# Start of the kernel reordered: split load semaphores, one scratch pair moved to other tiles, weight preparation moved forward, and the common start gate removed

A Trainium2 kernel in raw Bass, reviewed for correctness before it was run.

## The reference

~~~python
import numpy as np
import jax
import jax.numpy as jnp
def _softmax(x, axis=-1):
    return jax.nn.softmax(x, axis=axis)
def _gelu(x):
    return jax.nn.gelu(x, approximate=True)
def _silu(x):
    return jax.nn.silu(x)
def _sigmoid(x):
    return jax.nn.sigmoid(x)
def _layernorm(x, axis=-1, eps=1e-05):
    m = jnp.mean(x, axis=axis, keepdims=True)
    v = jnp.var(x, axis=axis, keepdims=True)
    return (x - m) / jnp.sqrt(v + eps)
def _scatter_add(tgt, idx, src, axis=0):
    return tgt.at[idx].add(src)
def _segment_sum(src, seg, n):
    return jax.ops.segment_sum(src, seg, n)
kernel_name = 'mk_gnn_resnorm_d2_gnn_r8_81a827'
def setup_inputs(seed: int=0):
    np.random.seed(seed)
    _w = jnp.asarray
    def _rec_inputs():
        import jax
        import jax.numpy as jnp
        _gk = jax.random.key(seed)
        x = -0.000202 + 1 * jax.random.normal(jax.random.fold_in(_gk, 1), (6250, 128), jnp.float32)
        src = jax.random.randint(jax.random.fold_in(_gk, 2), (100000,), 0, 6250, jnp.int32)
        dst = jax.random.randint(jax.random.fold_in(_gk, 3), (100000,), 0, 6250, jnp.int32)
        _o = jnp.argsort(dst, stable=True)
        src = src[_o]
        dst = dst[_o]
        edge_attr_128 = -8.62073e-06 + 0.999901 * jax.random.normal(jax.random.fold_in(_gk, 12), (100000, 128), jnp.float32)
        edge_type_100 = jax.random.randint(jax.random.fold_in(_gk, 14), (100000,), 0, 100, jnp.int32)
        return (x, src, dst, edge_attr_128, edge_type_100)
    x, src, dst, edge_attr_128, edge_type_100 = _rec_inputs()
    def _L0_gnn_setup():
        import jax, jax.numpy as jnp
        import numpy as np
        N_NODES, N_EDGES = (6250, 31250)
        IN_FEAT, OUT_FEAT, NUM_RELS, NUM_HEADS = (128, 128, 100, 4)
        key = jax.random.key(seed)
        ks = jax.random.split(key, 7)
        h = jax.random.normal(ks[0], (N_NODES, OUT_FEAT), dtype=jnp.float32)
        e = jax.random.normal(ks[1], (N_EDGES, IN_FEAT), dtype=jnp.float32)
        fc_w = jax.random.normal(ks[2], (NUM_HEADS * OUT_FEAT, IN_FEAT), dtype=jnp.float32) * 0.05
        attn = jax.random.normal(ks[3], (NUM_RELS, NUM_HEADS, OUT_FEAT), dtype=jnp.float32) * 0.05
        rel = jax.random.randint(ks[4], (N_EDGES,), 0, NUM_RELS, dtype=jnp.int64)
        src = jax.random.randint(ks[5], (N_EDGES,), 0, N_NODES, dtype=jnp.int64)
        dst = jax.random.randint(ks[6], (N_EDGES,), 0, N_NODES, dtype=jnp.int64)
        return {'h': h, 'e': e, 'fc_w': fc_w, 'attn': attn, 'rel': rel, 'src': src, 'dst': dst}
    _L0_gnn_all = _L0_gnn_setup()
    _L0_gnn_in = {k: v for k, v in _L0_gnn_all.items() if k in ('fc_w', 'attn')}
    del _L0_gnn_all
    def _L1_gnn_setup():
        import jax, jax.numpy as jnp
        import numpy as np
        N_NODES = 6250
        N_EDGES = 200000
        D = 128
        NEG_SLOPE = 0.01
        key = jax.random.key(seed)
        ks = jax.random.split(key, 8)
        features = jax.random.normal(ks[0], (N_NODES, D), dtype=jnp.float32)
        edge_index = jax.random.randint(ks[1], (2, N_EDGES), 0, N_NODES, dtype=jnp.int64)
        W = jax.random.normal(ks[2], (D, D), dtype=jnp.float32) * (1.0 / np.sqrt(D))
        b = jax.random.normal(ks[3], (D,), dtype=jnp.float32) * 0.01
        a1_w = jax.random.normal(ks[4], (D,), dtype=jnp.float32) * (1.0 / np.sqrt(D))
        a1_b = jax.random.normal(ks[5], (1,), dtype=jnp.float32) * 0.01
        a2_w = jax.random.normal(ks[6], (D,), dtype=jnp.float32) * (1.0 / np.sqrt(D))
        a2_b = jax.random.normal(ks[7], (1,), dtype=jnp.float32) * 0.01
        return {'features': features, 'edge_index': edge_index, 'W': W, 'b': b, 'a1_w': a1_w, 'a1_b': a1_b, 'a2_w': a2_w, 'a2_b': a2_b}
    _L1_gnn_all = _L1_gnn_setup()
    _L1_gnn_in = {k: v for k, v in _L1_gnn_all.items() if k in ('W', 'b', 'a1_w', 'a1_b', 'a2_w', 'a2_b')}
    del _L1_gnn_all
    return {'x': x, 'src': src, 'dst': dst, 'edge_attr_128': edge_attr_128, 'edge_type_100': edge_type_100, 'L0_gnn_fc_w': _L0_gnn_in['fc_w'], 'L0_gnn_attn': _L0_gnn_in['attn'], 'L1_gnn_W': _L1_gnn_in['W'], 'L1_gnn_b': _L1_gnn_in['b'], 'L1_gnn_a1_w': _L1_gnn_in['a1_w'], 'L1_gnn_a1_b': _L1_gnn_in['a1_b'], 'L1_gnn_a2_w': _L1_gnn_in['a2_w'], 'L1_gnn_a2_b': _L1_gnn_in['a2_b']}
def reference(x, src, dst, edge_attr_128, edge_type_100, L0_gnn_fc_w, L0_gnn_attn, L1_gnn_W, L1_gnn_b, L1_gnn_a1_w, L1_gnn_a1_b, L1_gnn_a2_w, L1_gnn_a2_b):
    import jax
    import jax.numpy as jnp
    def _L0_gnn_ref(h, e, fc_w, attn, rel, src, dst):
        import jax, jax.numpy as jnp
        import numpy as np
        N_NODES, N_EDGES = (6250, 31250)
        IN_FEAT, OUT_FEAT, NUM_RELS, NUM_HEADS = (128, 128, 100, 4)
        num_heads, out_feat = (attn.shape[1], attn.shape[2])
        f = (e @ fc_w.T).reshape(-1, num_heads, out_feat)
        w = attn[rel]
        feat = jnp.sum(jax.nn.leaky_relu(w * f, negative_slope=0.2), axis=1)
        msg = h[src] + feat
        return jax.ops.segment_sum(msg, dst, num_segments=h.shape[0])
    def _L1_gnn_ref(features, edge_index, W, b, a1_w, a1_b, a2_w, a2_b):
        import jax, jax.numpy as jnp
        import numpy as np
        N_NODES = 6250
        N_EDGES = 200000
        D = 128
        NEG_SLOPE = 0.01
        n = features.shape[0]
        h = features @ W.T + b
        s1 = h @ a1_w + a1_b[0]
        s2 = h @ a2_w + a2_b[0]
        src = edge_index[0]
        dst = edge_index[1]
        e = s1[src] + s2[dst]
        e = jnp.where(e >= 0, e, NEG_SLOPE * e)
        m = jax.ops.segment_max(e, src, num_segments=n)
        ex = jnp.exp(e - m[src])
        denom = jax.ops.segment_sum(ex, src, num_segments=n)
        att = ex / denom[src]
        out = jax.ops.segment_sum(att[:, None] * h[dst], src, num_segments=n)
        return out
    edge_index = jnp.stack([src, dst])
    x = _layernorm(x + _L0_gnn_ref(x, edge_attr_128, L0_gnn_fc_w, L0_gnn_attn, edge_type_100, src, dst), axis=-1)
    x = _layernorm(x + _L1_gnn_ref(x, edge_index, L1_gnn_W, L1_gnn_b, L1_gnn_a1_w, L1_gnn_a1_b, L1_gnn_a2_w, L1_gnn_a2_b), axis=-1)
    return x
_drawn_inputs = setup_inputs
def setup_inputs(seed=0):
    import zlib
    import numpy as np
    out = dict(_drawn_inputs(seed))
    spreads = {}
    factors = {'L1_gnn_b': 5.977}
    for name, (base, spread) in spreads.items():
        noise = np.random.default_rng([zlib.crc32(name.encode()), seed]).standard_normal(out[name].shape)
        drawn = base * np.exp(spread * noise) if base else spread * noise
        out[name] = jnp.asarray(drawn.astype(out[name].dtype))
    for name, factor in factors.items():
        out[name] = (out[name] * factor).astype(out[name].dtype)
    return out
~~~

## The kernel before

This version passed the check below.

Parts that the change does not touch are left out, as marked.

~~~python
from contextlib import ExitStack
import concourse.bass as bass
from concourse import mybir
ALU = mybir.AluOpType
ACT = mybir.ActivationFunctionType
AX = mybir.AxisListType
F32 = mybir.dt.float32
BF16 = mybir.dt.bfloat16
I32 = mybir.dt.int32
U16 = mybir.dt.uint16
F16 = mybir.dt.float16
P = 128
N = 6250
E = 100000
NP = P * -(-N // P)
BN = 122
BMUL, BSHIFT = 2149, 18
NS = -(-N // BN)
NX = NS * BN
NLAST = N - (NS - 1) * BN
PMAIN = 112
CHUNKS = [(q, min(q + 8, NS)) for q in range(0, NS, 8)]
HC = 4
HCHUNKS = NS // HC
TG = 4
GE = TG * P
G0 = 4 * -(-E // (4 * GE))
EP = G0 * GE
T0 = G0 * TG
HALF = T0 // 2
# ... lines 31 to 33 left out
W = 64
NREL, NH = 100, 4
D4 = NH * P
SLOTS = 4
S1 = 8
LAG = 5
AHEAD = 5
D1 = 4
HROW = P + 2
HX = P + 3
OROW = P + 1
BIG = 1.0e30
SLOPE0, SLOPE1, EPS = 0.2, 0.01, 1e-5
J = 32
PARTS3 = 3
RSLOTS = 4
RLAG = 3
CH = -(-T1 // P)
TS = CH * P * P
TRASH = 2 * TS
MAX_PASSES = max(-(-NP // W), GE // J)
PASS_IN = 16 * TG * G0 // SLOTS
PASS_SC = 16 * G0 // SLOTS
PAIR_BITS = 10
def build(nc, x, x_t, e, src_pg, dst_pg, dst_g, rel_g, fcT, attn, WT, Wn, b, a1, a1b, a2, a2b, out):
    with ExitStack() as ctx:
        def sb(name, shape, dt=F32):
            return ctx.enter_context(nc.sbuf_tensor(name, shape, dt))
        def sem(name):
            return ctx.enter_context(nc.semaphore(name))
        def sems(name, n):
            return [sem(f"{name}{i}") for i in range(n)]
        base_dram = nc.dram_tensor("base_dram", (2, G0), I32).ap()
        table = nc.dram_tensor("sorted_edges", (TRASH + NS * J, 1), F32).ap()
        h_dram = nc.dram_tensor("h_rows", (NX, HROW), F32).ap()
        loc_dram = nc.dram_tensor("sorted_sources", (TS // GE, GE), BF16).ap()
# ... lines 70 to 171 left out
        dst_win = tmp[0:G0 // 2, 0:2 * GE].rearrange("p (j k) -> p j k", j=2)
        bk_i, t_a, t_b, pos_i = [tmp[:, 2 * GE + j * T0:2 * GE + (j + 1) * T0] for j in range(4)]
        cc, cum = [accT[0:NS, 2 * GE + j * T0:2 * GE + (j + 1) * T0] for j in (4, 5)]
        w_flat = w_sb[:, :, :, :].rearrange("p a b k -> p (a b k)")
        tab = w_flat[:, 0:2 * CH * P].rearrange("p (s k) -> p s k", s=2)
        tab_sum = e_sb[:, :, :, :].rearrange("p s u k -> p (s u k)")[:, 0:CH * P]
        src_i, dst_i = [w_flat[:, j * T0:(j + 1) * T0].bitcast(I32) for j in range(2)]
        mT = accT[:, 0:SLOTS * GE // 2].bitcast(BF16).rearrange("p (s k) -> p s k", s=SLOTS)
        pen = accT[:, S1 * GE // 2:S1 * GE // 2 + SLOTS * GE].rearrange("p (s k) -> p s k", s=SLOTS)
        hg_all = room[:, 0:S1 * TG * HROW].rearrange("p (s u k) -> p s u k", s=S1, u=TG)
        hg = [hg_all[:, k, :, :] for k in range(S1)]
# ... lines 183 to 186 left out
        loc_i = y_high[:, 0:CH * P].bitcast(I32)
        loc_b = hs[:, :, :].rearrange("p a k -> p (a k)")[:, GE:GE + CH * P // 2].bitcast(BF16)
        loc_row = z[:, 1, :, :].rearrange("p a k -> p (a k)").bitcast(BF16).rearrange("p (s k) -> p s k", s=RSLOTS)
        at_f, at_r = z_flat[0:NREL, 0:D4], z_flat[0:NREL, D4:2 * D4]
        pos = [y_flat[:, 0:T0], z_flat[:, 0:T0]]
        hs_flat = hs[:, :, :].rearrange("p a k -> p (a k)")
        spots = [f.rearrange("p (u k) -> p u k", u=TG)
                 for f in (z_flat[:, 0:GE], z_flat[:, GE:2 * GE], w_flat[:, GE:2 * GE], hs_flat[:, GE:2 * GE])]
        junk = hs[:, :, :].rearrange("p a k -> p (a k)")[:, 0:GE]
        sd = y_flat[:, 0:CH * P].bitcast(I32)
        ssf = y_high[:, 0:CH * P]
        s1_rest = accT[:, 0:G1]
        both = z_flat[:, 0:CH * P].bitcast(I32)
        msg_flat = msg[:, :, :, :].rearrange("p s u k -> p (s u k)")
        blk_f, live = [msg_flat[:, j * G1:(j + 1) * G1] for j in range(2)]
        ge = msg_flat[0:NS, 2 * G1:3 * G1]
        s1_parts = msg_flat[:, TG * HROW:TG * HROW + 2 * G1].bitcast(BF16)[:, 0:G1 * PARTS3].rearrange(
            "p (g c) -> p g c", c=PARTS3)
        before = accT[0:NS, 2 * GE:2 * GE + T0]
        before_v = before.rearrange("b (g u) -> b g u", u=TG)
        cum_v = cum.rearrange("b (g u) -> b g u", u=TG)
        bk_b = e_sb[:, 0, :, :].rearrange("p u k -> p (u k)").bitcast(BF16)[:, 0:T0]
        off = e_sb[:, 1, :, :].rearrange("p u k -> p (u k)").bitcast(F16)[:, 0:T0]
        pair_b = z[:, 1, :, :].rearrange("p a k -> p (a k)").bitcast(BF16)[:, 0:T0]
        in_pair = [y_high.bitcast(BF16)[:, j * T0:(j + 1) * T0] for j in range(2)]
        low_f, high_f = z_flat[:, 0:T0], y_high[:, 0:T0]
        low_i, high_i, pair_i = low_f.bitcast(I32), high_f.bitcast(I32), y_flat[:, 0:T0].bitcast(I32)
        one_row = xg[0:NS, :, :, :].rearrange("p s u k -> p (s u k)")[:, 0:T0]
        FP = [ctx.enter_context(nc.psum_tensor(f"FP{i}", [P, 2, 512], F32)) for i in range(2)]
        WP = [ctx.enter_context(nc.psum_tensor(f"WP{i}", [P, 512], F32)) for i in range(2)]
        def turned(q):
            return FP[q // HC % 2][0:BN, 0, q % HC * P:(q % HC + 1) * P]
        def h_raw(q):
            bank = (FP[q // HC % 2][0:BN, 1, :], WP[q // HC % 2][0:BN, :])[q % HC // 2]
            return bank[:, q % 2 * HX:(q % 2 + 1) * HX]
        EPS_T = ctx.enter_context(nc.psum_tensor("EP", [P, 512], F32))
        AP_ = ctx.enter_context(nc.psum_tensor("AP", [P, 512], F32))
        def rows_of(k):
            return FP[k % 2][:, 0, :]
        def back_of(k):
            return (EPS_T[:, 0:2 * TG * PARTS3], FP[0][:, 1, 0:2 * TG * PARTS3])[k % 2]
        def sums_of(k):
            return (AP_[:, 0:OROW], FP[1][:, 1, 0:OROW])[k % 2]
        s_load = sem("s_load")
        xt_in = sem("xt_in")
        acc_free = sem("acc_free")
        acc_zero = sem("acc_zero")
        s_wcen = sem("s_wcen")
        s_wcc = sem("s_wcc")
        o_zero = sem("o_zero")
        s_iota = sem("s_iota")
        dve_step = sem("dve_step")
        s_const = sem("s_const")
        s_basew = sem("s_basew")
        s_basef = sem("s_basef")
        s_baser = sem("s_baser")
        s_fillm = sem("s_fillm")
# ... lines 244 to 250 left out
        s_blk = sem("s_blk")
        s_rank = sem("s_rank")
        s_wa = sem("s_wa")
        s_wac = sem("s_wac")
        n_rs = sem("n_rs")
        fin_act = sem("fin_act")
        fin_dve = sem("fin_dve")
        s_picked = sem("s_picked")
        s_member = sem("s_member")
        s_pk = sem("s_pk")
        e_in = sems("e_in", SLOTS)
        rel_in = sems("rel_in", 2)
        xg_in = sems("xg_in", SLOTS)
        sc_in = sems("sc_in", SLOTS)
        s_long = sem("s_long")
        s_longd = sem("s_longd")
        s_bconst = sem("s_bconst")
        boh_ready = sem("boh_ready")
        joh_ready = sem("joh_ready")
# ... lines 270 to 338 left out
        decay_ready = sem("decay_ready")
        ed_ready = sem("ed_ready")
        pr_ready = sem("pr_ready")
        sm_read = sem("sm_read")
        spots_ready = sem("spots_ready")
        h_scaled = sem("h_scaled")
        step_done = sem("step_done")
        st_ready = sem("st_ready")
        s_out = sem("s_out")
        NLOADS = 14
        def pass_count(eng):
            eng.wait_ge(s_passes, 1)
            return eng.value_load(passes[0:1, 0:1], min_val=1, max_val=MAX_PASSES)
        def group_count(eng):
            eng.wait_ge(s_count, 1)
            return eng.value_load(more_groups[0:1, 0:1], min_val=0, max_val=G1 - G1_LEAST)
        def meet(eng, p):
            eng.sem_inc(pass_end, 1)
            eng.wait_ge(pass_go, p + 1)
            eng.sem_inc(meet_turn, 1)
        block = ctx.enter_context(nc.Block())
        @block.sync
        def _(sp):
            sp.dma_start(src_i[:, :], src_pg).then_inc(s_load, 16)
            sp.dma_start(dst_win[:, :, :], dst_g.rearrange("(p j k) -> p j k", j=2, k=GE)).then_inc(s_load, 16)
            sp.dma_start(dst_i[:, :], dst_pg).then_inc(s_load, 16)
            sp.dma_start(fc_sb[:, :], fcT).then_inc(s_load, 16)
            sp.dma_start(at_f[:, :], attn).then_inc(s_load, 16)
            sp.dma_start(wt_sb[:, 0:P], WT).then_inc(s_load, 16)
            sp.dma_start(w_out[:, :], Wn).then_inc(s_load, 16)
            for rep, row in ((b_rep[:, 0:P], b), (a_rep[:, 0, :], a2), (a_rep[:, 1, :], a1)):
                sp.dma_start(rep, row.rearrange("(o k) -> o k", o=1).to_broadcast([P, P])).then_inc(s_load, 16)
            for j, (col, bias) in enumerate(((a2, a2b), (a1, a1b))):
                sp.dma_start(a_col[:, j:j + 1], col.rearrange("(k o) -> k o", o=1)).then_inc(s_load, 16)
                sp.dma_start(ab_rep[:, j:j + 1],
                             bias.rearrange("(o k) -> o k", o=1).to_broadcast([P, 1])).then_inc(s_load, 16)
            sp.wait_ge(s_basef, 1)
            sp.dma_start(base_dram.rearrange("c (p j) -> p c j", j=2), bas_f[:, :, :]).then_inc(s_basew, 16)
            sp.wait_ge(s_basew, 16)
            sp.dma_start(win_rep[:, :, :].rearrange("p c g -> p (c g)"),
                         base_dram.rearrange("(o c) g -> o (c g)", o=1).to_broadcast([P, 2 * G0])
                         ).then_inc(s_baser, 16)
            sp.wait_ge(s_fillm, 1)
            sp.dma_start(table[0:TRASH, :].rearrange("(c p r) k -> p c (r k)", p=P, r=D4),
                         zero.rearrange("p (o r) -> p o r", o=1).to_broadcast([P, TRASH // (P * D4), D4])
                         ).then_inc(s_filled, 16)
            sp.wait_ge(acc_free, 1)
            sp.dma_start(accT[:, 0:N], x_t).then_inc(xt_in, 16)
            sp.wait_ge(s_pk, 1)
            def group(g, k, lead):
                if not lead:
                    sp.wait_ge(f_done, 2 * (g - SLOTS + 1))
                sp.dma_start(e_sb[:, k % SLOTS, :, :],
                             e[bass.ds(g * P, P), :].rearrange("p (u k) -> p u k", u=TG)).then_inc(e_in[k % SLOTS], 16)
                if k >= 2 or not lead:
                    sp.wait_ge(rel_absd, g - 1)
                sp.dma_start(rel_sb[:, k % 2, :],
                             rel_g[bass.ds(g, 1), :].to_broadcast([NREL, GE])).then_inc(rel_in[k % 2], 16)
            with sp.Fori(0, pass_count(sp)) as p:
                for k in range(SLOTS):
# ... lines 399 to 401 left out
                for k in range(SLOTS):
                    sp.wait_ge(sc_in[k], PASS_SC * (p + 1))
                    sp.sem_inc(sp_turn, 1)
                sp.wait_ge(pass_end, 4)
                for signal in (*pass_sems, pass_end):
                    sp.sem_clear(signal)
                sp.sem_inc(pass_go, 1)
            for side_of in range(2):
                sp.dma_start(tab[:, side_of, :].rearrange("p (c r) -> p c r", r=P),
                             table[side_of * TS:(side_of + 1) * TS, :].rearrange("(c p r) k -> p c (r k)", p=P, r=P)
                             ).then_inc(s_srt, 16)
            def sources(g, k, lead):
                if not lead:
                    sp.wait_ge(mT_ready, g - RSLOTS + 1)
                sp.dma_start(loc_row[:, k % RSLOTS, :],
                             loc_dram[bass.ds(g, 1), :].to_broadcast([P, GE])).then_inc(loc_in[k % RSLOTS], 16)
            for c in range(HCHUNKS):
                sp.wait_ge(n_hb, HC * (c + 1))
# ... lines 420 to 445 left out
        def _(pool):
# ... lines 447 to 486 left out
            def group1(g, k, lead):
                pool.wait_ge(i1_ready, g + 1)
                if not lead:
                    pool.wait_ge(step_done, g - S1 + 5)
                pool.sem_inc(pool_turn, 1)
                for u in range(TG):
                    pool.indirect_dma_start(hg[k][:, u, :], None, h_dram[:, :], bass.IndirectOffsetOnAxis(
# ... lines 494 to 502 left out
            for q0, q1 in CHUNKS:
                full = min(q1, NS - 1)
                pool.wait_ge(fin_act, q1 // 2)
                pool.wait_ge(fin_dve, q1 // 2)
                pool.dma_start(out[q0 * BN:full * BN, :].rearrange("(b p) k -> p b k", p=BN)[PMAIN:BN, :, :],
                               xn[PMAIN:BN, q0:full, :]).then_inc(out_small, 16)
            pool.wait_ge(out_small, 16 * len(CHUNKS))
        @block.scalar
        def _(act):
            act.wait_ge(s_const, 2)
            act.wait_ge(s_pk, 1)
            def numbers(g, k, lead):
                if not lead:
                    act.wait_ge(xg_in[k], PASS_IN * p + 16 * TG + (g - k - SLOTS) * 16)
                nc.scalar.activation(pks[:, k, :], pk[:, bass.ds(g, 1), :].rearrange("p o k -> p (o k)"),
                                     ACT.Copy).then_inc(pk_ready, 1)
            def relation(g, k, lead):
                act.wait_ge(rel_in[k % 2], 16 + (g - k % 2) * 8)
                if not (lead and k == 0):
                    act.wait_ge(rel_ready, g)
# ... lines 523 to 529 left out
            def copy(g, k, lead, u):
                act.wait_ge(w_done, TG * g + u + 1)
                if u % 2 == 0 and not (lead and 2 * k + u // 2 < 2):
                    act.wait_ge(z_done, 2 * g + u // 2 - 1)
                nc.scalar.activation(w_sb[:, u // 2, u % 2, :], WP[u % 2][:, :], ACT.Copy).then_inc(w_copied, 1)
            def blocks(g, k, lead):
                if k >= 2 or not lead:
                    act.wait_ge(r_done, g - 1)
                for u in range(TG):
                    ins = nc.scalar.activation(boh[:, k % 2, u, :],
                                               onehot[:, :, bass.ds(g * TG + u, 1)].rearrange("p b o -> p (b o)"),
                                               ACT.Identity, bias=0.0, scale=pay[:, bass.ds(g * TG + u, 1)])
# ... lines 542 to 604 left out
            def decays(g, k, lead):
                act.wait_ge(m_ready, g + 1)
                if k >= SLOTS or not lead:
                    act.wait_ge(st_ready, g - 3)
                nc.scalar.activation(decay[:, k % SLOTS:k % SLOTS + 1], dm[:, k % SLOTS:k % SLOTS + 1], ACT.Exp).then_inc(decay_ready, 1)
            def probs(g, k, lead):
                act.wait_ge(ed_ready, g + 1)
# ... lines 612 to 667 left out
        def _(pe):
            for q in range(NS):
                pe.wait_ge(s_oh, q + 1)
                for hf in range(2):
                    mm = pe.matmul(WP[hf][0:NS, 0:HALF], sel[:, NS - 1 - q:2 * NS - 1 - q],
                                   onehot[:, q, hf * HALF:(hf + 1) * HALF], start=(q == 0), stop=(q == NS - 1))
            mm.then_inc(s_cnt, 1)
            pe.wait_ge(s_pad, 1)
            pe.matmul(EPS_T[0:NS, 0:1], tri[0:NS, 0:NS], pad_f[:, :], start=True, stop=True).then_inc(s_bb, 1)
            pe.wait_ge(s_long, 1)
            pe.matmul(AP_[:, 0:NS], ones[0:NS, :], long_diag[:, :], start=True, stop=True).then_inc(s_longd, 1)
            pe.wait_ge(s_ge, 1)
            pe.wait_ge(s_passes, 1)
            pe.matmul(AP_[:, 0:G1], ones[0:NS, :], ge[:, :], start=True, stop=True).then_inc(s_bb, 1)
            pe.wait_ge(s_tb, 1)
            for m in range(NS // 2):
                if m >= 2:
                    pe.wait_ge(s_picked, m - 1)
                for hf in range(2):
                    part = slice(hf * HALF, (hf + 1) * HALF)
                    pe.matmul(FP[m % 2][:, hf, 0:HALF], tri_b[:, :], onehot[:, 2 * m, part], start=True, stop=False)
                    pe.matmul(FP[m % 2][:, hf, 0:HALF], tri_high[:, :], onehot[:, 2 * m + 1, part], start=False,
                              stop=False)
                    mm = pe.matmul(FP[m % 2][:, hf, 0:HALF], pair_col[:, m:m + 1].to_broadcast([P, P]), off[:, part],
                                   start=False, stop=True)
                mm.then_inc(s_rank, 1)
            pe.matmul(WP[0][:, 0:2], w_out[:, :], a_col[:, :], start=True, stop=True).then_inc(s_wa, 1)
            pe.wait_ge(s_wac, 1)
            pe.matmul(WP[1][:, 0:HX], cen[:, :], wt_sb[:, :], start=True, stop=True).then_inc(s_wcen, 1)
            pe.wait_ge(s_wcc, 1)
            pe.wait_ge(s_const, 2)
            def products(g, k, lead, u):
                pair = 2 * g + u // 2
                if u == 0:
                    pe.wait_ge(e_in[k], 16 + (g - k) * 4)
                if u % 2 == 0 and not (lead and 2 * k + u // 2 < 2):
                    pe.wait_ge(z_done, pair - 1)
                mm = pe.matmul(FP[u // 2][:, u % 2, :], e_sb[:, k, u, :], fc_sb[:, :],
                               start=True, stop=True)
                if u % 2 == 1:
# ... lines 708 to 712 left out
                for j in range(3):
                    mm = pe.matmul(WP[u % 2][:, :], rel_oh[:, k % 2, u * P:(u + 1) * P], at_p[:, j, :],
                                   start=(j == 0), stop=(j == 2))
                mm.then_inc(w_done, 1)
            def aggregate(g, k, lead):
# ... lines 718 to 721 left out
                for u in range(TG):
                    mm = pe.matmul(AP_[:, 0:W], msg[:, k % 2, u, :], doh[:, k % 2, u, :], start=(u == 0),
                                   stop=(u == TG - 1))
                mm.then_inc(agg_done, 1)
            def compact(g, k, lead):
# ... lines 727 to 730 left out
                for u in range(TG):
                    mm = pe.matmul(EPS_T[0:NS, 0:J], boh[:, k % 2, u, :], joh[:, k % 2, u, :],
                                   start=(u == 0), stop=(u == TG - 1))
                mm.then_inc(r_done, 1)
# ... lines 735 to 771 left out
            pe.wait_ge(t_cast, 1)
            pe.transpose(EPS_T[0:NS, 0:BN], h_sb[:, :, HX - 1], ident[0:BN, 0:BN]).then_inc(n_s1t, 1)
            pe.wait_ge(n_s1c, 1)
            pe.matmul(AP_[:, 0:G1], s1t[:, :], bg[:, :], start=True, stop=True).then_inc(n_s1g, 1)
# ... lines 776 to 825 left out
        def _(dve):
# ... lines 827 to 835 left out
            v.memset(one_row[:, :], 1.0)
            v.memset(off[:, :], 0.0)
            v.memset(neg_big[:, :], -BIG)
            v.memset(eps_col[:, :], EPS)
# ... lines 840 to 850 left out
            v.tensor_scalar(ident[:, :], iota_row[:, :], iota_col[:, 0:1], None, ALU.is_equal)
            v.tensor_scalar(cen[:, :], iota_row[:, :], iota_col[:, 0:1], None, ALU.is_equal)
            v.tensor_scalar(ident_b[:, :], iota_row[:, :], iota_col[:, 0:1], None, ALU.is_equal)
            v.tensor_scalar(tri[:, :], iota_row[:, :], iota_col[:, 0:1], None, ALU.is_gt)
            link(v.tensor_scalar(tri_b[:, :], iota_row[:, :], iota_col[:, 0:1], None, ALU.is_gt))
            v.tensor_scalar(cen[:, :], cen[:, :], 1.0 / P, None, ALU.subtract)
            cols = ident_b[:, 0:NS].rearrange("p (m c) -> p m c", c=2)
            v.tensor_scalar(tri_high[:, :], tri_b[:, :], float(1 << PAIR_BITS), None, ALU.mult)
            v.scalar_tensor_tensor(pair_col[:, :], cols[:, :, 1], float(1 << PAIR_BITS), cols[:, :, 0], ALU.mult,
                                   ALU.add)
            dve.wait_ge(s_load, 16 * NLOADS)
            v.tensor_reduce(bas_f[:, 1, :], dst_win[:, :, :], AX.X, ALU.max)
            link(v.tensor_reduce(bas_f[:, 0, :], dst_win[:, :, :], AX.X, ALU.min))
            v.tensor_tensor(bas_f[:, 1, :], bas_f[:, 1, :], bas_f[:, 0, :], ALU.subtract).then_inc(s_basef, 1)
            link(v.tensor_scalar(bk_i[:, :], src_i[:, :], BMUL, None, ALU.mult))
            link(v.tensor_scalar(bk_i[:, :], bk_i[:, :], BSHIFT, None, ALU.arith_shift_right))
            link(v.tensor_copy(bk_b[:, :], bk_i[:, :]))
            for q in range(NS):
                v.tensor_scalar(onehot[:, q, :], bk_b[:, :], float(q), None, ALU.is_equal).then_inc(s_oh, 1)
            link(v.tensor_copy(at_p[:, 0, :], at_f[:, :]))
            link(v.tensor_tensor(at_r[:, :], at_f[:, :], at_p[:, 0, :], ALU.subtract))
            link(v.tensor_copy(at_p[:, 1, :], at_r[:, :]))
            link(v.tensor_tensor(at_f[:, :], at_r[:, :], at_p[:, 1, :], ALU.subtract))
            v.tensor_copy(at_p[:, 2, :], at_f[:, :]).then_inc(s_const, 1)
            dve.wait_ge(s_const, 2)
            link(v.memset(pos[1], 0.0))
            link(v.tensor_scalar(pos_i[:, :], bk_i[:, :], 1, None, ALU.bitwise_and))
            link(v.tensor_copy(odd_b[:, :], pos_i[:, :]))
            link(v.tensor_scalar(pos_i[:, :], bk_i[:, :], 1, None, ALU.arith_shift_right))
            v.tensor_copy(pair_b, pos_i[:, :])
            v.tensor_scalar(pk[:, :, :].rearrange("p g u -> p (g u)"), src_i[:, :], N - 1, None, ALU.min)
            v.scalar_tensor_tensor(t_b[:, :], bk_i[:, :], float(BN), src_i[:, :], ALU.mult, ALU.subtract)
            link(v.tensor_scalar(t_a[:, :], dst_i[:, :], 256, P - 1, ALU.mult, ALU.add))
            v.tensor_tensor(pay[:, :], t_a[:, :], t_b[:, :], ALU.add)
            dve.wait_ge(s_baser, 16)
            v.tensor_tensor(dloc[:, :].rearrange("p (g u) -> p g u", u=TG),
                            dst_i[:, :].rearrange("p (g u) -> p g u", u=TG),
                            base_rep.rearrange("p (g o) -> p g o", o=1).to_broadcast([P, G0, TG]), ALU.subtract)
            link(v.tensor_reduce(passes[:, :], span_rep, AX.X, ALU.max))
            link(v.tensor_scalar(passes[:, :], passes[:, :], W, None, ALU.add))
            link(v.tensor_scalar(passes[:, :], passes[:, :], W.bit_length() - 1, None, ALU.arith_shift_right))
            dve.wait_ge(s_cnt, 1)
            for hf in range(2):
                link(v.tensor_copy(cc[:, hf * HALF:(hf + 1) * HALF], WP[hf][0:NS, 0:HALF]))
            link(v.tensor_tensor_scan(cum[:, :], one_row[:, :], cc[:, :], 0.0, ALU.mult, ALU.add))
            link(v.tensor_scalar(tot_i[:, :], cum[:, T0 - 1:T0], 1.0, float(GE - 1), ALU.max, ALU.add))
            link(v.tensor_scalar(tot_i[:, :], tot_i[:, :], 9, 9, ALU.arith_shift_right, ALU.logical_shift_left))
            v.tensor_copy(pad_f[:, :], tot_i[:, :]).then_inc(s_pad, 1)
            link(v.tensor_tensor(before, cum[:, :], cc[:, :], ALU.subtract))
            v.tensor_tensor(off[0:NS, :].rearrange("b (g u) -> b g u", u=TG), before_v,
                            before_v[:, :, 0:1].to_broadcast([NS, G0, TG]), ALU.subtract).then_inc(s_tb, 1)
            link(v.tensor_tensor(left[:, :], cum_v[:, :, TG - 1], before_v[:, :, 0], ALU.subtract))
            link(v.tensor_reduce(longest[:, :], left[:, :], AX.X, ALU.max))
            v.tensor_scalar(long_diag[:, :], ident[0:NS, 0:NS], longest[:, 0:1], None, ALU.mult).then_inc(s_long, 1)
            dve.wait_ge(s_bb, 1)
# ... lines 906 to 908 left out
            dve.wait_ge(s_longd, 1)
            link(v.tensor_reduce(long_all[:, :], AP_[:, 0:NS], AX.X, ALU.max))
            link(v.tensor_scalar(run_passes[:, :], long_all[:, :], float(J - 1), None, ALU.add))
            link(v.tensor_scalar(run_passes[:, :], run_passes[:, :], J.bit_length() - 1, None, ALU.arith_shift_right))
            link(v.tensor_tensor(passes[:, :], passes[:, :], run_passes[:, :], ALU.max))
            v.tensor_scalar(shift[:, :], passes[:, :], float(J), float(J), ALU.mult, ALU.subtract).then_inc(s_passes, 1)
            dve.wait_ge(s_passes, 1)
            link(v.scalar_tensor_tensor(first[:, :], first[:, :], shift[0:NS, 0:1], trash[:, :], ALU.add, ALU.subtract))
            v.tensor_scalar(spot[:, :], before_v[:, :, 0], first[:, 0:1], None, ALU.add)
            link(v.tensor_scalar(left[:, :], left[:, :], shift[0:NS, 0:1], None, ALU.subtract))
            link(v.scalar_tensor_tensor(spot_m[:, :], left[:, :], 0.0, spot[:, :], ALU.is_gt, ALU.mult))
            dve.sem_inc(acc_free, 1)
            v.memset(accT[:, N:], 0.0).then_inc(acc_zero, 1)
            v.tensor_scalar(spot_i[:, :], spot_m[:, :], trash[:, 0:1], None, ALU.add)
            link(v.tensor_scalar(ge[:, :], iota_i[0:NS, 0:G1], float(GE), None, ALU.mult))
            v.tensor_scalar(ge[:, :], ge[:, :], end_f[:, 0:1], None, ALU.is_ge).then_inc(s_ge, 1)
            dve.wait_ge(s_bb, 2)
            link(v.tensor_copy(blk_f[:, :], AP_[:, 0:G1]))
            v.tensor_scalar(bg[:, :], blk_f[0:NS, :], iota_col[0:NS, 0:1], None, ALU.is_equal)
            link(v.memset(start_b[:, 0:1], 1.0))
            link(v.tensor_tensor(start_b[:, 1:G1], blk_f[:, 1:G1], blk_f[:, 0:G1 - 1], ALU.not_equal))
            v.tensor_scalar(start_b[:, :], start_b[:, :], -2.0 * BIG, BIG, ALU.mult, ALU.add)
            v.tensor_scalar(blk_i[:, :], blk_f[:, :], float(OROW), None, ALU.mult).then_inc(s_blk, 1)
            link(v.tensor_scalar(live[:, :], blk_f[:, :], float(NS), None, ALU.is_lt))
            link(v.tensor_reduce(n_live[:, :], live[:, :], AX.X, ALU.add))
            link(v.tensor_scalar(more_groups[:, :], n_live[:, :], float(S1 - 1), None, ALU.add))
            link(v.tensor_scalar(more_groups[:, :], more_groups[:, :], S1.bit_length() - 1, S1.bit_length() - 1,
                                 ALU.arith_shift_right, ALU.logical_shift_left))
            v.tensor_scalar(more_groups[:, :], more_groups[:, :], G1_LEAST, None, ALU.subtract).then_inc(s_count, 1)
            def members_of(m):
                if m >= 2:
                    dve.wait_ge(s_picked, m - 1)
                v.tensor_scalar(in_pair[m % 2], pair_b, float(m), None, ALU.is_equal).then_inc(s_member, 1)
            members_of(0)
            for m in range(NS // 2):
# ... lines 944 to 946 left out
                dve.wait_ge(s_rank, m + 1)
                v.copy_predicated(pos[m % 2].rearrange("p (a c) -> p a c", a=2),
                                  in_pair[m % 2].bitcast(U16).rearrange("p (a c) -> p a c", a=2),
                                  FP[m % 2][:, :, 0:HALF]).then_inc(s_picked, 1)
            dve.wait_ge(s_picked, NS // 2)
            link(v.tensor_tensor(pair_i, pos[0], pos[1], ALU.add))
            v.tensor_scalar(high_i, pair_i, PAIR_BITS, None, ALU.arith_shift_right)
            link(v.tensor_scalar(low_i, pair_i, (1 << PAIR_BITS) - 1, None, ALU.bitwise_and))
            link(v.copy_predicated(low_f, odd_b[:, :].bitcast(U16), high_f))
            v.tensor_scalar(rank[:, :], low_i, shift[:, 0:1], None, ALU.subtract)
            dve.wait_ge(s_wa, 1)
            v.memset(wt_sb[:, P:P + 1], 0.0)
            v.memset(b_rep[:, P:P + 1], 1.0)
            v.tensor_copy(wt_sb[:, P + 1:HX], WP[0][:, 0:2]).then_inc(s_wac, 1)
            for j in range(2):
                link(v.tensor_tensor_reduce(dot[:, :], b_rep[:, 0:P], a_rep[:, j, :], 1.0, 0.0, ALU.mult, ALU.add,
                                            dm[:, j:j + 1]))
            link(v.tensor_tensor(b_rep[:, P + 1:HX], dm[:, 0:2], ab_rep[:, :], ALU.add))
            dve.wait_ge(s_wcen, 1)
            link(v.tensor_copy(wt_sb[:, :], WP[1][:, 0:HX]))
            dve.sem_inc(s_wcc, 1)
            dve.wait_ge(s_filled, 16)
            dve.wait_ge(acc_zero, 1)
            dve.wait_ge(xt_in, 16)
            dve.sem_inc(s_pk, 1)
            def window(g, k, lead):
                if k >= 2 or not lead:
                    dve.wait_ge(agg_done, g - 1)
                v.tensor_tensor(doh[:, k % 2, :, :],
                                iota_row[:, 0:W].rearrange("p (o w) -> p o w", o=1).to_broadcast([P, TG, W]),
                                dloc[:, bass.ds(g * TG, TG)].rearrange("p (u o) -> p u o", o=1)
                                .to_broadcast([P, TG, W]), ALU.is_equal).then_inc(doh_ready, 1)
            def records(g, k, lead):
                if not (lead and k < 2):
                    dve.wait_ge(r_done, g - 1)
                v.tensor_tensor(joh[:, k % 2, :, :], iota_row[:, 0:J].rearrange("p (o w) -> p o w", o=1)
                                .to_broadcast([P, TG, J]),
                                rank[:, bass.ds(g * TG, TG)].rearrange("p (u o) -> p u o", o=1)
                                .to_broadcast([P, TG, J]), ALU.is_equal).then_inc(joh_ready, 1)
            def accumulate(g, k, lead):
# ... lines 987 to 998 left out
            def slope(g, k, lead):
# ... lines 1000 to 1002 left out
                v.scalar_tensor_tensor(y[:, :, :, :], z[:, :, :, :], SLOPE0, z[:, :, :, :], ALU.mult,
                                       ALU.max).then_inc(y_done, 1)
            def halve(g, k, lead):
                dve.wait_ge(y_done, g + 1)
# ... lines 1007 to 1037 left out
            with dve.Fori(0, pass_count(dve)) as p:
# ... lines 1039 to 1045 left out
                accumulate(G0 - 2, SLOTS - 2, False)
                v.tensor_scalar(dloc[:, :], dloc[:, :], float(W), None, ALU.subtract).then_inc(win_step, 1)
                dve.wait_ge(joh_ready, G0)
                v.tensor_scalar(rank[:, :], rank[:, :], float(J), None, ALU.add).then_inc(win_step, 1)
                dve.wait_ge(r_copied, 2 * G0)
                v.tensor_scalar(spot[:, :], spot[:, :], float(J), None, ALU.subtract).then_inc(win_step, 1)
                v.tensor_scalar(left[:, :], left[:, :], float(J), None, ALU.add).then_inc(win_step, 1)
                dve.wait_ge(win_step, 7 * p + 4)
# ... lines 1054 to 1058 left out
                dve.wait_ge(acc_done, G0)
                v.tensor_scalar(base_rep, base_rep, W, NP, ALU.add, ALU.min).then_inc(win_step, 1)
                dve.wait_ge(win_step, 7 * p + 7)
                meet(dve, p)
# ... lines 1063 to 1148 left out
            def edge_lrelu(g, k, lead):
                dve.wait_ge(edge_summed, g + 1)
                v.scalar_tensor_tensor(el[:, 1, :], el[:, 0, :], SLOPE1, el[:, 0, :], ALU.mult,
                                       ALU.max).then_inc(edge_sloped, 1)
            def edge_shift(g, k, lead):
                dve.wait_ge(edge_sloped, g + 1)
                if k >= 2 or not lead:
                    dve.wait_ge(pr_ready, g - 1)
                v.tensor_tensor(ed[:, k % 2, :], el[:, 1, :], sm[:, :, 1], ALU.subtract).then_inc(ed_ready, 1)
            def maximum(g, k, lead):
                dve.wait_ge(pen_ready, g + 1)
# ... lines 1160 to 1163 left out
            def max_old(g, k, lead):
                if k >= 1 or not lead:
                    dve.wait_ge(m_ready, g)
                v.tensor_tensor(top_old[:, :], top[:, :], start_b[:, bass.ds(g, 1)].to_broadcast([P, 2]),
                                ALU.min).then_inc(old_ready, 1)
            def max_raw(g, k, lead):
                dve.wait_ge(v_done, g + 1)
                dve.wait_ge(old_ready, g + 1)
                v.scalar_tensor_tensor(top[:, 0:1], vmax[:, :], s1g[:, bass.ds(g, 1)], top_old[:, 0:1], ALU.add,
                                       ALU.max).then_inc(raw_ready, 1)
            def part(at, j):
                return mparts[:, bass.ds(at, 1), 1, j:j + 1].rearrange("p o a -> p (o a)")
            def max_lrelu(g, k, lead, at):
                dve.wait_ge(raw_ready, g + 1)
                v.scalar_tensor_tensor(top[:, 1:2], top[:, 0:1], SLOPE1, top[:, 0:1], ALU.mult, ALU.max)
                v.scalar_tensor_tensor(part(at, 0), top[:, 0:1], SLOPE1, top[:, 0:1], ALU.mult,
                                       ALU.max).then_inc(top_ready, 1)
            def max_rest(g, k, lead, at):
                dve.wait_ge(top_ready, g + 1)
# ... lines 1183 to 1185 left out
                v.tensor_tensor(part(at, 1), top[:, 1:2], part(at, 0), ALU.subtract)
                v.tensor_tensor(dm[:, k % SLOTS:k % SLOTS + 1], top_old[:, 1:2], top[:, 1:2], ALU.subtract).then_inc(rest_ready, 1)
            def max_out(g, k, lead, at):
                dve.wait_ge(rest_ready, g + 1)
                v.tensor_tensor(part(at, 2), rest[:, :], part(at, 1), ALU.subtract).then_inc(m_ready, 1)
            dve.wait_ge(s_ssf, 1)
            def spread(g, k, lead):
# ... lines 1193 to 1266 left out
def kernel(x, src, dst, edge_attr_128, edge_type_100, L0_gnn_fc_w, L0_gnn_attn, L1_gnn_W, L1_gnn_b, L1_gnn_a1_w,
# ... lines 1268 to 1296 left out
    args = [nc.dram_tensor(k, a.shape, mybir.dt.from_np(a.dtype), kind="ExternalInput").ap()
            for k, a in arrays.items()]
    args.append(nc.dram_tensor("out_x2", (N, P), F32, kind="ExternalOutput").ap())
# ... lines 1300 to 1303 left out
~~~

## The change

The change shortens the serial prologue. The bucket one-hots start as soon as the source indices land, the window reduction runs in the middle of that loop, and the centred-weight computation moves ahead of the rank matmuls. Scratch `bk_b` and `off` leave `e_sb` for `boh` and `doh`, so edge loads can start early. The single gate `s_pk` goes away. Each engine then starts its first pass on its own dependencies: `s_passes` for SP and Activation, `s_picked` for the TensorE.

~~~diff
--- before.py
+++ after.py
@@ -204,10 +204,10 @@
             "p (g c) -> p g c", c=PARTS3)
         before = accT[0:NS, 2 * GE:2 * GE + T0]
         before_v = before.rearrange("b (g u) -> b g u", u=TG)
         cum_v = cum.rearrange("b (g u) -> b g u", u=TG)
-        bk_b = e_sb[:, 0, :, :].rearrange("p u k -> p (u k)").bitcast(BF16)[:, 0:T0]
-        off = e_sb[:, 1, :, :].rearrange("p u k -> p (u k)").bitcast(F16)[:, 0:T0]
+        bk_b = boh[:, :, :, :].rearrange("p s u k -> p (s u k)").bitcast(BF16)[:, 0:T0]
+        off = doh[:, :, :, :].rearrange("p s u k -> p (s u k)").bitcast(F16)[:, 0:T0]
         pair_b = z[:, 1, :, :].rearrange("p a k -> p (a k)").bitcast(BF16)[:, 0:T0]
         in_pair = [y_high.bitcast(BF16)[:, j * T0:(j + 1) * T0] for j in range(2)]
         low_f, high_f = z_flat[:, 0:T0], y_high[:, 0:T0]
         low_i, high_i, pair_i = low_f.bitcast(I32), high_f.bitcast(I32), y_flat[:, 0:T0].bitcast(I32)
@@ -227,8 +227,10 @@
             return (EPS_T[:, 0:2 * TG * PARTS3], FP[0][:, 1, 0:2 * TG * PARTS3])[k % 2]
         def sums_of(k):
             return (AP_[:, 0:OROW], FP[1][:, 1, 0:OROW])[k % 2]
         s_load = sem("s_load")
+        s_src = sem("s_src")
+        s_win = sem("s_win")
         xt_in = sem("xt_in")
         acc_free = sem("acc_free")
         acc_zero = sem("acc_zero")
         s_wcen = sem("s_wcen")
@@ -256,9 +258,8 @@
         fin_act = sem("fin_act")
         fin_dve = sem("fin_dve")
         s_picked = sem("s_picked")
         s_member = sem("s_member")
-        s_pk = sem("s_pk")
         e_in = sems("e_in", SLOTS)
         rel_in = sems("rel_in", 2)
         xg_in = sems("xg_in", SLOTS)
         sc_in = sems("sc_in", SLOTS)
@@ -344,9 +345,9 @@
         h_scaled = sem("h_scaled")
         step_done = sem("step_done")
         st_ready = sem("st_ready")
         s_out = sem("s_out")
-        NLOADS = 14
+        NLOADS = 12
         def pass_count(eng):
             eng.wait_ge(s_passes, 1)
             return eng.value_load(passes[0:1, 0:1], min_val=1, max_val=MAX_PASSES)
         def group_count(eng):
@@ -358,10 +359,10 @@
             eng.sem_inc(meet_turn, 1)
         block = ctx.enter_context(nc.Block())
         @block.sync
         def _(sp):
-            sp.dma_start(src_i[:, :], src_pg).then_inc(s_load, 16)
-            sp.dma_start(dst_win[:, :, :], dst_g.rearrange("(p j k) -> p j k", j=2, k=GE)).then_inc(s_load, 16)
+            sp.dma_start(src_i[:, :], src_pg).then_inc(s_src, 16)
+            sp.dma_start(dst_win[:, :, :], dst_g.rearrange("(p j k) -> p j k", j=2, k=GE)).then_inc(s_win, 16)
             sp.dma_start(dst_i[:, :], dst_pg).then_inc(s_load, 16)
             sp.dma_start(fc_sb[:, :], fcT).then_inc(s_load, 16)
             sp.dma_start(at_f[:, :], attn).then_inc(s_load, 16)
             sp.dma_start(wt_sb[:, 0:P], WT).then_inc(s_load, 16)
@@ -383,9 +384,8 @@
                          zero.rearrange("p (o r) -> p o r", o=1).to_broadcast([P, TRASH // (P * D4), D4])
                          ).then_inc(s_filled, 16)
             sp.wait_ge(acc_free, 1)
             sp.dma_start(accT[:, 0:N], x_t).then_inc(xt_in, 16)
-            sp.wait_ge(s_pk, 1)
             def group(g, k, lead):
                 if not lead:
                     sp.wait_ge(f_done, 2 * (g - SLOTS + 1))
                 sp.dma_start(e_sb[:, k % SLOTS, :, :],
@@ -509,9 +509,8 @@
             pool.wait_ge(out_small, 16 * len(CHUNKS))
         @block.scalar
         def _(act):
             act.wait_ge(s_const, 2)
-            act.wait_ge(s_pk, 1)
             def numbers(g, k, lead):
                 if not lead:
                     act.wait_ge(xg_in[k], PASS_IN * p + 16 * TG + (g - k - SLOTS) * 16)
                 nc.scalar.activation(pks[:, k, :], pk[:, bass.ds(g, 1), :].rearrange("p o k -> p (o k)"),
@@ -678,8 +677,12 @@
             pe.matmul(AP_[:, 0:NS], ones[0:NS, :], long_diag[:, :], start=True, stop=True).then_inc(s_longd, 1)
             pe.wait_ge(s_ge, 1)
             pe.wait_ge(s_passes, 1)
             pe.matmul(AP_[:, 0:G1], ones[0:NS, :], ge[:, :], start=True, stop=True).then_inc(s_bb, 1)
+            pe.matmul(WP[0][:, 0:2], w_out[:, :], a_col[:, :], start=True, stop=True).then_inc(s_wa, 1)
+            pe.wait_ge(s_wac, 1)
+            pe.matmul(WP[1][:, 0:HX], cen[:, :], wt_sb[:, :], start=True, stop=True).then_inc(s_wcen, 1)
+            pe.wait_ge(s_wcc, 1)
             pe.wait_ge(s_tb, 1)
             for m in range(NS // 2):
                 if m >= 2:
                     pe.wait_ge(s_picked, m - 1)
@@ -690,12 +693,9 @@
                               stop=False)
                     mm = pe.matmul(FP[m % 2][:, hf, 0:HALF], pair_col[:, m:m + 1].to_broadcast([P, P]), off[:, part],
                                    start=False, stop=True)
                 mm.then_inc(s_rank, 1)
-            pe.matmul(WP[0][:, 0:2], w_out[:, :], a_col[:, :], start=True, stop=True).then_inc(s_wa, 1)
-            pe.wait_ge(s_wac, 1)
-            pe.matmul(WP[1][:, 0:HX], cen[:, :], wt_sb[:, :], start=True, stop=True).then_inc(s_wcen, 1)
-            pe.wait_ge(s_wcc, 1)
+            pe.wait_ge(s_picked, NS // 2)
             pe.wait_ge(s_const, 2)
             def products(g, k, lead, u):
                 pair = 2 * g + u // 2
                 if u == 0:
@@ -857,17 +857,20 @@
             cols = ident_b[:, 0:NS].rearrange("p (m c) -> p m c", c=2)
             v.tensor_scalar(tri_high[:, :], tri_b[:, :], float(1 << PAIR_BITS), None, ALU.mult)
             v.scalar_tensor_tensor(pair_col[:, :], cols[:, :, 1], float(1 << PAIR_BITS), cols[:, :, 0], ALU.mult,
                                    ALU.add)
-            dve.wait_ge(s_load, 16 * NLOADS)
-            v.tensor_reduce(bas_f[:, 1, :], dst_win[:, :, :], AX.X, ALU.max)
-            link(v.tensor_reduce(bas_f[:, 0, :], dst_win[:, :, :], AX.X, ALU.min))
-            v.tensor_tensor(bas_f[:, 1, :], bas_f[:, 1, :], bas_f[:, 0, :], ALU.subtract).then_inc(s_basef, 1)
+            dve.wait_ge(s_src, 16)
             link(v.tensor_scalar(bk_i[:, :], src_i[:, :], BMUL, None, ALU.mult))
             link(v.tensor_scalar(bk_i[:, :], bk_i[:, :], BSHIFT, None, ALU.arith_shift_right))
             link(v.tensor_copy(bk_b[:, :], bk_i[:, :]))
             for q in range(NS):
                 v.tensor_scalar(onehot[:, q, :], bk_b[:, :], float(q), None, ALU.is_equal).then_inc(s_oh, 1)
+                if q == NS // 2:
+                    dve.wait_ge(s_win, 16)
+                    v.tensor_reduce(bas_f[:, 1, :], dst_win[:, :, :], AX.X, ALU.max)
+                    link(v.tensor_reduce(bas_f[:, 0, :], dst_win[:, :, :], AX.X, ALU.min))
+                    v.tensor_tensor(bas_f[:, 1, :], bas_f[:, 1, :], bas_f[:, 0, :], ALU.subtract).then_inc(s_basef, 1)
+            dve.wait_ge(s_load, 16 * NLOADS)
             link(v.tensor_copy(at_p[:, 0, :], at_f[:, :]))
             link(v.tensor_tensor(at_r[:, :], at_f[:, :], at_p[:, 0, :], ALU.subtract))
             link(v.tensor_copy(at_p[:, 1, :], at_r[:, :]))
             link(v.tensor_tensor(at_f[:, :], at_r[:, :], at_p[:, 1, :], ALU.subtract))
@@ -921,8 +924,19 @@
             v.memset(accT[:, N:], 0.0).then_inc(acc_zero, 1)
             v.tensor_scalar(spot_i[:, :], spot_m[:, :], trash[:, 0:1], None, ALU.add)
             link(v.tensor_scalar(ge[:, :], iota_i[0:NS, 0:G1], float(GE), None, ALU.mult))
             v.tensor_scalar(ge[:, :], ge[:, :], end_f[:, 0:1], None, ALU.is_ge).then_inc(s_ge, 1)
+            dve.wait_ge(s_wa, 1)
+            v.memset(wt_sb[:, P:P + 1], 0.0)
+            v.memset(b_rep[:, P:P + 1], 1.0)
+            v.tensor_copy(wt_sb[:, P + 1:HX], WP[0][:, 0:2]).then_inc(s_wac, 1)
+            for j in range(2):
+                link(v.tensor_tensor_reduce(dot[:, :], b_rep[:, 0:P], a_rep[:, j, :], 1.0, 0.0, ALU.mult, ALU.add,
+                                            dm[:, j:j + 1]))
+            link(v.tensor_tensor(b_rep[:, P + 1:HX], dm[:, 0:2], ab_rep[:, :], ALU.add))
+            dve.wait_ge(s_wcen, 1)
+            link(v.tensor_copy(wt_sb[:, :], WP[1][:, 0:HX]))
+            dve.sem_inc(s_wcc, 1)
             dve.wait_ge(s_bb, 2)
             link(v.tensor_copy(blk_f[:, :], AP_[:, 0:G1]))
             v.tensor_scalar(bg[:, :], blk_f[0:NS, :], iota_col[0:NS, 0:1], None, ALU.is_equal)
             link(v.memset(start_b[:, 0:1], 1.0))
@@ -952,24 +966,12 @@
             link(v.tensor_tensor(pair_i, pos[0], pos[1], ALU.add))
             v.tensor_scalar(high_i, pair_i, PAIR_BITS, None, ALU.arith_shift_right)
             link(v.tensor_scalar(low_i, pair_i, (1 << PAIR_BITS) - 1, None, ALU.bitwise_and))
             link(v.copy_predicated(low_f, odd_b[:, :].bitcast(U16), high_f))
-            v.tensor_scalar(rank[:, :], low_i, shift[:, 0:1], None, ALU.subtract)
-            dve.wait_ge(s_wa, 1)
-            v.memset(wt_sb[:, P:P + 1], 0.0)
-            v.memset(b_rep[:, P:P + 1], 1.0)
-            v.tensor_copy(wt_sb[:, P + 1:HX], WP[0][:, 0:2]).then_inc(s_wac, 1)
-            for j in range(2):
-                link(v.tensor_tensor_reduce(dot[:, :], b_rep[:, 0:P], a_rep[:, j, :], 1.0, 0.0, ALU.mult, ALU.add,
-                                            dm[:, j:j + 1]))
-            link(v.tensor_tensor(b_rep[:, P + 1:HX], dm[:, 0:2], ab_rep[:, :], ALU.add))
-            dve.wait_ge(s_wcen, 1)
-            link(v.tensor_copy(wt_sb[:, :], WP[1][:, 0:HX]))
-            dve.sem_inc(s_wcc, 1)
+            link(v.tensor_scalar(rank[:, :], low_i, shift[:, 0:1], None, ALU.subtract))
             dve.wait_ge(s_filled, 16)
             dve.wait_ge(acc_zero, 1)
             dve.wait_ge(xt_in, 16)
-            dve.sem_inc(s_pk, 1)
             def window(g, k, lead):
                 if k >= 2 or not lead:
                     dve.wait_ge(agg_done, g - 1)
                 v.tensor_tensor(doh[:, k % 2, :, :],
~~~

## The check

The check is the build for the chip, then a run in the instruction-level simulator with its race detector on. The run must end, and the outputs must be finite and agree with the reference within bounds. The ways it can end:

A. it passes
B. a data race: two accesses to the same memory (SBUF, PSUM or DRAM) that nothing orders, a PSUM bank conflict among them
C. a semaphore race: a wait that different increments can meet, or an increment or clear that is not ordered with a wait and can change what the wait sees
D. deadlock or hang: instructions wait on each other for ever, whether the build finds the cycle, the simulator stops, or the run times out
E. NaN or inf turns up in an output or on the way
F. wrong values: finite, but they differ from the reference by more than the check allows
G. a read of memory that was never written or still holds another tile's data, or an access out of bounds
H. the build refuses the kernel: no space, an operand or instruction that the hardware rules do not allow, or a check of the builder such as low-precision accumulation
I. the chip stops the program with an error

## The review, before the run

Sizes: G0 = 196, T0 = 784, HALF = 392, NS = 52, so there are 26 bucket pairs.

**What `s_pk` used to protect**
- **Edge loads into `e_sb`.** SP now issues them after `sp.wait_ge(acc_free, 1)` and the `s_passes` wait inside `pass_count(sp)`. The two visible prologue views of `e_sb`, `bk_b` and `off`, have moved. `tab_sum` is used much later.
- **`boh` against `bk_b`.** Activation writes `boh` in `blocks`, and its first two slots have no `r_done` wait. The last reads of `bk_b` are the DVE one-hots, which precede the `s_passes` increment in DVE order. The pass count makes Activation wait for `s_passes`. `pay`, `pk` and `onehot` are also complete by then.
- **`doh` against `off`.** `off` is read by the rank matmuls. Its next writer is `window` on DVE, after `dve.wait_ge(s_rank, m + 1)` has reached 26. Safe.
- **`xg` against `one_row`.** The gathers follow `pk_ready`, hence Activation, hence `s_passes`. The scan that reads `one_row` is earlier.
- **`w_sb` against `src_i` and `dst_i`.** `copy` needs `w_done`, which TensorE raises only after the picks. DVE finished with both index views before `s_passes`.
- **FP banks.** `products` overwrites FP, which DVE reads in `copy_predicated`. The new `pe.wait_ge(s_picked, NS // 2)` orders this.
- **Table fill, `acc_zero`, `xt_in`.** DVE still waits for all three before its pass. Scatters depend on `r_copied`, then compaction, then `joh_ready`, so they follow `s_filled` transitively. `accumulate` runs on DVE itself.

**View sizes**
- `boh` must hold 2·4·52 = 416 words, since `pay` is too large for bf16. That is 832 bf16 against 784 needed.
- `doh` has 2·4·64 = 512 words, multiplied with fp32 `msg`. That is 1024 fp16 against 784.

**Load counts**
- There were 14 loads. Two moved to `s_src` and `s_win`, leaving dst_i, fc, attn, WT, Wn, three replicated rows and four column or bias loads: 12.
- `bk_i` waits `s_src`, and the reduction waits `s_win`. Everything else that DVE reads follows the full 192 on `s_load`. TensorE gets `w_out` and `a_col` transitively through DVE's signals.

**Moved weight block**
- TensorE runs: `s_ge`, `s_passes`, AP matmul, `s_wa`, wait `s_wac`, `s_wcen`, wait `s_wcc`, `s_tb`, ranks. DVE raises `s_ge`, then waits `s_wa`, raises `s_wac`, waits `s_wcen`, raises `s_wcc`, then waits `s_bb` at 2. There is no cycle.
- `WP[0]` and `WP[1]` held the counts. DVE copied them with `link` before `s_pad`, which TensorE awaited. The AP result stays intact until `blk_f` takes it, because ranks use FP only.
- `wt_sb` is rewritten only after `s_wcen`, and `dm` has no other prologue user.
- TensorE consumes `WP[1]` again only after `s_wcc` and `s_picked`.

**Same-engine ordering on VectorE**
- The Trainium skill's VectorE page says a read after a write on that engine still needs a semaphore.
- `rank` is now the last write before the passes and gained `link`. The in-loop `bas_f` chain keeps its own.

**Semaphores**
- `s_picked` has one incrementer and 26 increments. The added and removed names change the total by one.
- No visible wait on `s_pk` remains.

**Least trusted**
- The definitions of `zero`, `dot`, `rel_sb` and `odd_b` are not shown. `zero` is used as a view, and the table fill reads it until `s_filled`.
- If `zero` lay in `e_sb` slots 2–3, the new early loads would write over bytes that this DMA reads. If `dot` lay over `pos` or `pair_b`, the moved block would spoil ranks; over `e_sb`, it would race with the loads.
- The visible alias list shows no such overlap. The views that did overlap `e_sb` were deliberately moved, so this remains residual risk.

Numerics are unchanged, since the same operations run on the same values.

Chances: A 0.70, B 0.17, C 0.02, D 0.02, E 0.01, F 0.03, G 0.02, H 0.02, I 0.01.

Forecast: A.

## The result

The version passed the check. It also gave the right result on a Trainium2 chip.

## An earlier try

An earlier version of this change failed with a data race:

~~~text
RaceCondition: Single-core race (core 0)
READ(rank_pay) without proper synchronization with prior op WRITE(rank_pay) which is DVE instruction #203, but this READ is only synchronized with DVE instructions through #202.
Prior Instruction I-30675 : DVE TensorScalarPtr wait:S[dve_step]>=50 out=[dt.float32@rank_pay_set:[[1568, 128], [1, 784]]] in=[dt.int32@z_set:[[2048, 128], [1, 784]], dt.float32@shift_set:[[1, 128], [1, 1]]] op0=AluOpType.subtract reverse0=False op1=AluOpType.bypass reverse1=False apply_transpose=False is_tensor_scalar_addr=False is_scalar_tensor_tensor=False is_tensor_tensor_scan=False negate_second_output=False 
Current Instruction I-30694 : DVE TensorTensor out=[dt.float32@joh_set:[[256, 128], [1, 128]]] in=[dt.float32@iota_row_set:[[128, 128], [0, 4], [1, 32]], dt.float32@rank_pay_set:[[1568, 128], [1, 4], [0, 32]]] op=AluOpType.is_equal  update:S[joh_ready]++1
~~~

From that version to this one:

~~~diff
--- before.py
+++ after.py
@@ -961,19 +961,19 @@
                 dve.wait_ge(s_rank, m + 1)
                 v.copy_predicated(pos[m % 2].rearrange("p (a c) -> p a c", a=2),
                                   in_pair[m % 2].bitcast(U16).rearrange("p (a c) -> p a c", a=2),
                                   FP[m % 2][:, :, 0:HALF]).then_inc(s_picked, 1)
             dve.wait_ge(s_picked, NS // 2)
             link(v.tensor_tensor(pair_i, pos[0], pos[1], ALU.add))
             v.tensor_scalar(high_i, pair_i, PAIR_BITS, None, ALU.arith_shift_right)
             link(v.tensor_scalar(low_i, pair_i, (1 << PAIR_BITS) - 1, None, ALU.bitwise_and))
             link(v.copy_predicated(low_f, odd_b[:, :].bitcast(U16), high_f))
-            v.tensor_scalar(rank[:, :], low_i, shift[:, 0:1], None, ALU.subtract)
+            link(v.tensor_scalar(rank[:, :], low_i, shift[:, 0:1], None, ALU.subtract))
             dve.wait_ge(s_filled, 16)
             dve.wait_ge(acc_zero, 1)
             dve.wait_ge(xt_in, 16)
             def window(g, k, lead):
                 if k >= 2 or not lead:
                     dve.wait_ge(agg_done, g - 1)
                 v.tensor_tensor(doh[:, k % 2, :, :],
                                 iota_row[:, 0:W].rearrange("p (o w) -> p o w", o=1).to_broadcast([P, TG, W]),
                                 dloc[:, bass.ds(g * TG, TG)].rearrange("p (u o) -> p u o", o=1)
~~~

## Which parts matter

Each of these was run through the same check:

- the change without its part at lines 682 to 697 (from `pe.wait_ge(s_tb, 1)`) of the kernel before: deadlocked ("DeadlockException: Deadlock detected! / simulate(): machine quiescent with 50 timeline(s) still parked — deadlock: /   core 0 I-1480: parked on SemWait { wait: SyncWait { sync_type: semaphore, id: 159, ant_name: Some("pk_ready"), wait_mode: sem_ge_imm, wait_value: Some(3), wait_reg: None }, receive_overhead_ns: 8 }")

## Why

The change takes away a gate and some incidental orderings, and puts specific ones in their place. Two runs show how narrow the margin was.

**Order of the weight block across two engines.** DVE's code order is now the `s_ge` increment, `dve.wait_ge(s_wa, 1)`, `dve.wait_ge(s_wcen, 1)`, `dve.wait_ge(s_bb, 2)`, and only then the picks that raise `s_picked`. TensorE's order matches: the `AP_` matmul, the `s_wa` matmul, `pe.wait_ge(s_wac, 1)`, the `s_wcen` matmul, `pe.wait_ge(s_wcc, 1)`, then the rank loop. No wait precedes its own supplier.

The run that kept the old TensorE lines deadlocked. There the `s_wa` matmul stands after the rank loop. At `m = 2` the loop reaches `pe.wait_ge(s_picked, m - 1)`, which needs 1. DVE's first pick stands after its `dve.wait_ge(s_wa, 1)`. So TensorE waits for a pick, and DVE waits for the matmul behind that wait. The tool prints only a waiter on `pk_ready`, one of 50 parked timelines. The cycle is read from the code, and that waiter fits as a consequence of it.

**The last write to `rank`.** In the kernel before, linked DVE work (the weight block) followed the unlinked `rank` write. Moving that block left `rank` as the last DVE computation before the passes. The earlier try raced there: the `joh` comparison read `rank` while synchronised only through DVE instruction #202, and the write was #203. The waits on `s_filled`, `acc_zero` and `xt_in` that follow did not cover it. The only edit from that try to the passing version is `link(v.tensor_scalar(rank[:, :], ...))`, so it decides this point. The body of `link` is left out; the wait on `dve_step` in the message suggests what it does.

**FP banks between the last picks and `products`.** Before, `s_wac` was raised after all picks, so TensorE's wait on it also protected FP. That cover is gone. The rank loop's last wait is at `m = 25` for 24 picks, so the picks for `m = 24` and `m = 25` could still be reading `FP[0]` and `FP[1]`. The new `pe.wait_ge(s_picked, NS // 2)` waits for all 26. Leaving out only that line was not run; by the lines printed it would expose a PSUM race.

**`off` and the early edge loads.** SP now starts loading `e_sb` after `acc_free` and `s_passes`, while TensorE may still be reading `off` in the rank matmuls. In its old place, `e_sb` slot 1, `off` could have been overwritten. In `doh`, the next writer is `window` on DVE, after `dve.wait_ge(s_rank, m + 1)` has reached 26. Leaving `off` in place was not run.

**`bk_b` in `boh`.** The one-hots that read it precede the `s_passes` increment in DVE order. Activation's `blocks` come later, provided its left-out loop uses `pass_count` as the SP and DVE loops do.

**WP and AP banks.** DVE copies the counts out of `WP` under `link` before `s_pad`, which TensorE has already awaited. `AP_[:, 0:G1]` survives until `blk_f`, since the matmuls in between write only `WP` and `FP`.

**Load counts.** Twelve DMAs remain on `s_load`: five plain, three replicated, four for columns and biases. `NLOADS = 12` matches. `s_src` and `s_win` each carry one load and are awaited at 16. Keeping 14 would leave DVE waiting for ever; that was not run.

The runs do not isolate every resource `s_pk` covered. The definitions of `zero` and `dot` are left out; the pass itself is the evidence for them.

## On a chip

A simulator pass leaves open whether real DMA and engine timing exposes an overlap that was not modelled; the Trainium skill's page "PSUM — Partial Sum Buffer" says two engines' colliding accesses to one bank and quadrant raise an error status, and that colliding reads mostly return wrong data. Here the version is also reported to have given the right result on a Trainium2 chip, though nothing shown tells how many runs that covers.

## The review in hindsight

The forecast was right. Three steps decided it, and each is supported by the code or a run.

The review traced both engines' orders through the moved block and concluded "There is no cycle." The run with the old TensorE lines deadlocked, so that order was essential.

It noted that "`rank` is now the last write before the passes and gained `link`". The earlier try without that `link` raced on exactly this value.

It saw that "The new `pe.wait_ge(s_picked, NS // 2)` orders this" for FP. It did not count that the loop's own waits stop at 24 of 26 picks, nor say that `s_wac` had given the cover before. The conclusion stands without that count.

The doubt about views defined in left-out lines was fair, and the pass closed it.

## What to carry to other kernels

When a block moves earlier, list what its waits and linked instructions ordered by accident, and restore each of those orders: in the earlier try, a write that had become the last before a loop lost its cover and raced. Move both sides of a cross-engine exchange together and compare the wait and increment order on each engine; moving only one side deadlocked here. The Trainium skill's page "VectorE: DVE Perf Modes" says a read after a write on that same engine is not safe by program order alone.
